# A change to a kernel

A Trainium2 kernel in Tile for eight cores. Each change is traced through the code before it is run; then its result is given, and at the end why.

## The inputs

From the reference program:

~~~python
kernel_name = 'mk_recurrent_d1_jaxref_r4_062429'
_drawn_inputs = setup_float32
def setup_float32(seed: int=0):
    np.random.seed(seed)
    _w = jnp.asarray
    def _L0_attn_setup():
        import jax, jax.numpy as jnp
        import numpy as np
        DIM = 256
        NUM_HEADS = 16
        DIM_HEAD = DIM // NUM_HEADS
        NORM = DIM_HEAD ** (-0.5)
        key = jax.random.key(0)
        k0, k1, k2, k3 = jax.random.split(key, 4)
        B, N = (2, 512)
        x = jax.random.normal(k0, (B, N, DIM), dtype=jnp.float32)
        Wq = jax.random.normal(k1, (NUM_HEADS, DIM_HEAD, DIM_HEAD), dtype=jnp.float32) * DIM_HEAD ** (-0.5)
        Wp = jax.random.normal(k2, (DIM, DIM), dtype=jnp.float32) * DIM ** (-0.5)
        bp = jax.random.normal(k3, (DIM,), dtype=jnp.float32) * 0.01
        return {'x': x, 'Wq': Wq, 'Wp': Wp, 'bp': bp}
    _L0_attn_in = _L0_attn_setup()
    def _L0_ffn_setup():
        import jax, jax.numpy as jnp
        import numpy as np
        import math
        BETA = 0.9
        THRESHOLD = 1.0
        NUM_STEPS = 5
        ALPHA = 2.0
        @jax.custom_vjp
        def spike_fn(u):
            return (u > 0).astype(u.dtype)
        def _spike_fwd(u):
            return (spike_fn(u), u)
        def _spike_bwd(u, g):
            s = jnp.pi / 2.0 * ALPHA * u
            return (g * (ALPHA / 2.0) / (1.0 + s * s),)
        spike_fn.defvjp(_spike_fwd, _spike_bwd)
        key = jax.random.key(0)
        k1, k2, k3 = jax.random.split(key, 3)
        n_embd = 256
        x = jax.random.normal(k1, (4, 512, n_embd), dtype=jnp.float32)
        W_fc = jax.random.normal(k2, (4 * n_embd, n_embd), dtype=jnp.float32) / math.sqrt(n_embd)
        W_proj = jax.random.normal(k3, (n_embd, 4 * n_embd), dtype=jnp.float32) / math.sqrt(4 * n_embd)
        return {'x': x, 'W_fc': W_fc, 'W_proj': W_proj}
    _L0_ffn_in = _L0_ffn_setup()
    _d = {'L0_attn_x': _L0_attn_in['x'], 'L0_attn_Wq': _L0_attn_in['Wq'], 'L0_attn_Wp': _L0_attn_in['Wp'], 'L0_attn_bp': _L0_attn_in['bp'], 'L0_ffn_W_fc': _L0_ffn_in['W_fc'], 'L0_ffn_W_proj': _L0_ffn_in['W_proj']}
    _x0 = _d['L0_attn_x']
    _d['L0_attn_x'] = jax.random.normal(jax.random.fold_in(jax.random.key(0), 1), (16, 1024, 256), dtype=_x0.dtype)
    del _x0
    return _d
def setup_float32(seed=0):
    import zlib
    import numpy as np
    out = dict(_drawn_inputs(seed))
    spreads = {}
    factors = {'L0_attn_bp': 8.0}
    for name, (base, spread) in spreads.items():
        noise = np.random.default_rng([zlib.crc32(name.encode()), seed]).standard_normal(out[name].shape)
        drawn = base * np.exp(spread * noise) if base else spread * noise
        out[name] = jnp.asarray(drawn.astype(out[name].dtype))
    for name, factor in factors.items():
        out[name] = (out[name] * factor).astype(out[name].dtype)
    return out
def setup_inputs():
    return {k: jnp.asarray(v).astype(jnp.bfloat16) for k, v in setup_float32(0).items()}
~~~

## The kernel

This version passes the check below.

~~~python
import concourse.bass as bass
from concourse import mybir
from concourse.masks import make_identity
A = mybir.ActivationFunctionType
O = mybir.AluOpType
BF = mybir.dt.bfloat16
F32 = mybir.dt.float32
I32 = mybir.dt.int32
CHUNKS = [(0, 0, 512), (0, 512, 512), (1, 0, 512), (1, 512, 256), (1, 768, 128), (1, 896, 128)]
def input_shard_spec():
    return {"L0_attn_x": (("core_a", "core_b", "hbm"), None, None)}
def kernel(tc, ins, outs):
    nc = tc.nc
    x, wq, wp, bp = ins["L0_attn_x"], ins["L0_attn_Wq"], ins["L0_attn_Wp"], ins["L0_attn_bp"]
    wfc, wpj = ins["L0_ffn_W_fc"], ins["L0_ffn_W_proj"]
    out = outs[0]
    PS = bass.MemoryType.PSUM
    with (
        nc.allow_low_precision(reason="bf16 operands of matmuls"),
        tc.tile_pool(name="one", bufs=1) as one,
        tc.tile_pool(name="work", bufs=2) as work,
        tc.tile_pool(name="ep", bufs=5) as ep,
        tc.tile_pool(name="ps_s", bufs=2, space=PS) as ps_s,
        tc.tile_pool(name="ps_o", bufs=1, space=PS) as ps_o,
        tc.tile_pool(name="ps_m", bufs=1, space=PS) as ps_m,
    ):
        xs = one.tile([128, 2, 8, 256], BF, name="xs")
        xv = [x[b, :, :].rearrange("(p j) d -> p j d", j=8) for b in range(2)]
        wq_s = one.tile([128, 2, 16], BF, name="wq_s")
        nc.sync.dma_start(out=xs[:, 0, 0:4, :], in_=xv[0][:, 0:4, :])
        nc.scalar.dma_start(out=xs[:, 0, 4:8, :], in_=xv[0][:, 4:8, :])
        nc.gpsimd.dma_start(out=wq_s[:], in_=wq[:, :, :].rearrange("(a h) e d -> (h e) a d", a=2))
        nc.sync.dma_start(out=xs[:, 1], in_=xv[1])
        wfc_s = one.tile([128, 8, 256], BF, name="wfc_s")
        nc.sync.dma_start(out=wfc_s[:], in_=wfc[:, :].rearrange("(c p) d -> p c d", p=128))
        wpj_s = one.tile([128, 2, 1024], BF, name="wpj_s")
        nc.sync.dma_start(out=wpj_s[:], in_=wpj[:, :].rearrange("(c p) f -> p c f", p=128))
        wp_s = one.tile([128, 2, 256], BF, name="wp_s")
        nc.sync.dma_start(out=wp_s[:], in_=wp[:, :].rearrange("(c p) d -> p c d", p=128))
        bp_s = one.tile([1, 256], BF, name="bp_s")
        nc.sync.dma_start(out=bp_s[:], in_=bp[:].unsqueeze(0))
        nc.scalar.preload_act_table(A.Exp)
        ident = one.tile([128, 128], BF, name="ident")
        make_identity(nc, ident[:])
        bmask = one.tile([128, 8, 16], BF, name="bmask")
        nc.gpsimd.memset(bmask[:], 1.0)
        nc.gpsimd.affine_select(out=bmask[:], in_=bmask[:], compare_op=O.is_ge, fill=0.0,
                                base=0, pattern=[[-16, 8], [0, 16]], channel_multiplier=1)
        nc.gpsimd.affine_select(out=bmask[:], in_=bmask[:], compare_op=O.is_ge, fill=0.0,
                                base=15, pattern=[[16, 8], [0, 16]], channel_multiplier=-1)
        wblk = one.tile([128, 4, 4, 32], BF, name="wblk")
        nc.gpsimd.memset(wblk[:], 0.0)
        sel = one.tile([128, 128], BF, name="sel")
        nc.gpsimd.memset(sel[:], 0.0)
        bias_k = one.tile([128, 1], F32, name="bias_k")
        for j in range(4):
            nc.gpsimd.memset(sel[32 * j:32 * j + 32, 32 * j + 16:32 * j + 17], -1.0)
            nc.gpsimd.memset(bias_k[32 * j:32 * j + 32, :], 1.0)
            nc.gpsimd.memset(bias_k[32 * j:32 * j + 16, :], 0.0)
        ones1 = one.tile([1, 128], BF, name="ones1")
        nc.gpsimd.memset(ones1[:], 1.0)
        va = one.tile([128, 2, 8, 16, 17], BF, name="va")
        nc.gpsimd.memset(va[:, :, :, :, 16:17], 1.0)
        def misc(shape, dt):
            return ps_m.tile(shape, dt, name="m", tag="m")
        wexp = one.tile([128, 2, 8, 16], BF, name="wexp")
        wv = one.tile([128, 2, 128], BF, name="wv")
        def build_wq():
            pw = misc([128, 2, 128], BF)
            for a in range(2):
                nc.gpsimd.tensor_tensor(out=wexp[:, a], in0=wq_s[:, a, :].unsqueeze(1).broadcast_to([128, 8, 16]), in1=bmask[:], op=O.mult)
                nc.tensor.transpose(pw[:, a, :], wexp[:, a].rearrange("p h d -> p (h d)"), ident[:])
            nc.scalar.copy(out=wv[:], in_=pw[:])
            for a in range(2):
                nc.gpsimd.tensor_copy(out=wblk[:, 2 * a:2 * a + 2, :, 0:16],
                                      in_=wv[:, a, :].rearrange("p (g h e) -> p g h e", g=2, h=4))
        xnt = one.tile([128, 2, 2, 1024], BF, name="xnt")
        def ln_stats(b, st):
            stats = work.tile([128, 8, 6], F32, name="stats")
            mv = work.tile([128, 8, 2], F32, name="mv")
            st["mv"] = mv
            for j in range(8):
                nc.vector.bn_stats(out=stats[:, j, :], in_=xs[:, b, j, :])
            for j in range(8):
                nc.vector.bn_aggr(out=mv[:, j, :], in_=stats[:, j, :])
        def ln_rstd(b, st):
            mv = st["mv"]
            v = work.tile([128, 8], F32, name="v")
            y = work.tile([128, 8], F32, name="rstd")
            nmr = work.tile([128, 8], F32, name="nmr")
            ii = work.tile([128, 8], I32, name="ii")
            tt = work.tile([128, 8], F32, name="tt")
            nc.vector.tensor_scalar(out=v[:], in0=mv[:, :, 1], scalar1=1e-5, scalar2=None, op0=O.add)
            nc.vector.tensor_scalar(out=ii[:], in0=v[:].bitcast(I32), scalar1=1, scalar2=None, op0=O.logical_shift_right)
            nc.vector.tensor_scalar(out=y[:].bitcast(I32), in0=ii[:], scalar1=-1.0, scalar2=float(0x5F3759DF), op0=O.mult, op1=O.add)
            for _ in range(3):
                nc.vector.tensor_tensor(out=tt[:], in0=y[:], in1=y[:], op=O.mult)
                nc.vector.tensor_tensor(out=tt[:], in0=tt[:], in1=v[:], op=O.mult)
                nc.vector.tensor_scalar(out=tt[:], in0=tt[:], scalar1=-0.5, scalar2=1.5, op0=O.mult, op1=O.add)
                nc.vector.tensor_tensor(out=y[:], in0=y[:], in1=tt[:], op=O.mult)
            nc.vector.scalar_tensor_tensor(out=nmr[:], in0=mv[:, :, 0], scalar=-1.0, in1=y[:], op0=O.mult, op1=O.mult)
            st["rstd"], st["nmr"] = y, nmr
            st["xn"] = work.tile([128, 8, 256], BF, name="xn")
        def ln_apply(b, st, js, eng):
            for j in js:
                if eng is nc.scalar:
                    nc.scalar.activation(st["xn"][:, j, :], xs[:, b, j, :], A.Identity, scale=st["rstd"][:, j:j + 1], bias=st["nmr"][:, j:j + 1])
                else:
                    eng.tensor_scalar(out=st["xn"][:, j, :], in0=xs[:, b, j, :], scalar1=st["mv"][:, j, 0:1], scalar2=st["rstd"][:, j:j + 1],
                                      op0=O.subtract, op1=O.mult)
        def ln_transpose(b, st, a, ps, eng):
            for j in range(8):
                nc.tensor.transpose(ps[:, j, :], st["xn"][:, j, 128 * a:128 * a + 128], ident[:])
            if eng is nc.scalar:
                nc.scalar.copy(out=xnt[:, b, a, :], in_=ps.rearrange("p j t -> p (j t)"))
            else:
                nc.vector.tensor_copy(out=xnt[:, b, a, :], in_=ps.rearrange("p j t -> p (j t)"))
        kt = one.tile([128, 2, 4, 1024], BF, name="kt")
        qt = one.tile([128, 2, 4, 1024], BF, name="qt")
        def proj_k(b, g, c, eng, ps=None):
            cs = slice(512 * c, 512 * c + 512)
            pk = ps if ps is not None else misc([128, 512], F32)[:]
            nc.tensor.matmul(pk, lhsT=wblk[:, g].rearrange("p h e -> p (h e)"), rhs=xnt[:, b, g // 2, cs], start=True, stop=True)
            if eng is nc.scalar:
                nc.scalar.activation(kt[:, b, g, cs], pk, A.Identity, bias=bias_k[:])
            else:
                nc.vector.tensor_scalar(out=kt[:, b, g, cs], in0=pk, scalar1=bias_k[:], scalar2=None, op0=O.add)
        def proj_q(b, g, c, eng, ps=None, sqe=None):
            cs = slice(512 * c, 512 * c + 512)
            sq = work.tile([128, 512], BF, name="sq")
            (sqe or nc.gpsimd).tensor_tensor(out=sq[:], in0=kt[:, b, g, cs], in1=kt[:, b, g, cs], op=O.mult)
            pq = ps if ps is not None else misc([128, 512], F32)[:]
            nc.tensor.matmul(pq, lhsT=wblk[:, g].rearrange("p h e -> p (h e)"), rhs=xnt[:, b, g // 2, cs], start=True, stop=False)
            nc.tensor.matmul(pq, lhsT=sel[:], rhs=sq[:], start=False, stop=True)
            if eng is nc.scalar:
                nc.scalar.copy(out=qt[:, b, g, cs], in_=pq)
            else:
                nc.vector.tensor_copy(out=qt[:, b, g, cs], in_=pq)
        def proj_v(b, jj):
            pv = misc([128, 2, 256], F32)
            for k in range(2):
                for a in range(2):
                    j = 2 * jj + k
                    nc.tensor.matmul(pv[:, k, 128 * a:128 * a + 128], lhsT=xnt[:, b, a, 128 * j:128 * j + 128], rhs=wv[:, a, :], start=True, stop=True)
            nc.vector.tensor_copy(out=va[:, b, 2 * jj:2 * jj + 2, :, 0:16], in_=pv[:].rearrange("p k (h e) -> p k h e", h=16))
        wfct = one.tile([128, 2, 1024], BF, name="wfct")
        wpjt = one.tile([128, 8, 256], BF, name="wpjt")
        wpt = one.tile([128, 2, 256], BF, name="wpt")
        def load_wfc(a):
            pt = misc([128, 8, 128], BF)
            for c in range(8):
                nc.tensor.transpose(pt[:, c, :], wfc_s[:, c, 128 * a:128 * a + 128], ident[:])
            nc.vector.tensor_copy(out=wfct[:, a, :], in_=pt[:].rearrange("p c f -> p (c f)"))
        def load_wpj(a):
            pt = misc([128, 8, 128], BF)
            for c in range(8):
                nc.tensor.transpose(pt[:, c, :], wpj_s[:, a, 128 * c:128 * c + 128], ident[:])
            nc.vector.tensor_copy(out=wpjt[:, :, 128 * a:128 * a + 128], in_=pt[:])
        def load_wp():
            pt = misc([128, 2, 2, 128], BF)
            for a in range(2):
                for c in range(2):
                    nc.tensor.transpose(pt[:, a, c, :], wp_s[:, c, 128 * a:128 * a + 128], ident[:])
            nc.vector.tensor_copy(out=wpt[:], in_=pt[:].rearrange("p a c d -> p a (c d)"))
        gate = one.tile([128, 16, 256], BF, name="gate")
        fst = {}
        def ffn_fc(b, c, f):
            if f == 0:
                fst["h"] = work.tile([128, 8, 512], BF, name="h")
            h = fst["h"]
            ph = misc([128, 512], F32)
            for a in range(2):
                nc.tensor.matmul(ph[:], lhsT=wfct[:, a, 128 * f:128 * f + 128], rhs=xnt[:, b, a, 512 * c:512 * c + 512], start=(a == 0), stop=(a == 1))
            r = work.tile([128, 512], F32, name="r")
            nc.vector.tensor_scalar(out=r[:], in0=ph[:], scalar1=0.0, scalar2=None, op0=O.max)
            nc.gpsimd.tensor_tensor(out=h[:, f, :], in0=r[:], in1=r[:], op=O.mult)
        def ffn_y(b, c, k):
            h = fst["h"]
            py = misc([128, 2, 256], F32)
            for i in range(2):
                for f in range(8):
                    nc.tensor.matmul(py[:, i, :], lhsT=h[:, f, 128 * (2 * k + i):128 * (2 * k + i) + 128], rhs=wpjt[:, f, :], start=(f == 0), stop=(f == 7))
            y = work.tile([128, 512], F32, name="y")
            nc.vector.tensor_copy(out=y[:], in_=py[:].rearrange("p a d -> p (a d)"))
            cnt = work.tile([128, 512], BF, name="cnt")
            nc.vector.tensor_scalar(out=cnt[:], in0=y[:], scalar1=1.0, scalar2=None, op0=O.is_gt)
            fst["y"], fst["mem"], fst["cnt"] = y, y, cnt
        def ffn_step():
            y, mem, cnt = fst["y"], fst["mem"], fst["cnt"]
            u = work.tile([128, 512], F32, name="u")
            nc.vector.scalar_tensor_tensor(out=u[:], in0=mem[:], scalar=0.9, in1=y[:], op0=O.mult, op1=O.add)
            nxt = work.tile([128, 512], F32, name="mem")
            nc.vector.scalar_tensor_tensor(out=nxt[:], in0=mem[:], scalar=1.0, in1=u[:], op0=O.is_gt, op1=O.subtract, reverse1=True)
            nc.vector.scalar_tensor_tensor(out=cnt[:], in0=nxt[:], scalar=1.0, in1=cnt[:], op0=O.is_gt, op1=O.add)
            fst["mem"] = nxt
        def ffn_gate(b, c, k):
            cnt = fst["cnt"]
            th = work.tile([128, 512], BF, name="th")
            nc.scalar.activation(th[:], cnt[:], A.Tanh, scale=0.1)
            t0 = b * 8 + 4 * c + 2 * k
            nc.vector.scalar_tensor_tensor(out=gate[:, t0:t0 + 2, :].rearrange("p a d -> p (a d)"), in0=th[:], scalar=1.0, in1=cnt[:], op0=O.add, op1=O.mult)
        state = {}
        def finish_group(ch, gs):
            b, t0, w = ch
            nt, ng = w // 128, len(gs)
            po = state.pop("po")
            rn = state["rn"]
            rc = work.tile([128, nt, 4 * ng], F32, name="rc")
            nc.vector.reciprocal(out=rc[:], in_=po[:, :, :, 16])
            nc.vector.tensor_tensor(out=rn[:, :, 64 * gs[0]:64 * gs[0] + 64 * ng].rearrange("p n (h e) -> p n h e", e=16), in0=po[:, :, :, 0:16],
                                    in1=rc[:].unsqueeze(3).broadcast_to([128, nt, 4 * ng, 16]), op=O.mult)
            if gs[-1] == 3:
                finish_chunk(ch)
        def finish_chunk(ch):
            b, t0, w = ch
            nt = w // 128
            last = ch == CHUNKS[-1]
            rn = state.pop("rn")
            j0 = t0 // 128
            mine = work.tile([128, nt, 256], BF, name="mine")
            kk = min(nt, 2)
            for k in range(0, nt, kk):
                pr = misc([128, 2, kk, 128], BF)
                for a in range(2):
                    for n in range(kk):
                        nc.tensor.transpose(pr[:, a, n, :], rn[:, k + n, 128 * a:128 * a + 128], ident[:])
                rt = work.tile([128, 2, kk * 128], BF, name="rt")
                nc.vector.tensor_copy(out=rt[:], in_=pr[:].rearrange("p a n t -> p a (n t)"))
                py = misc([128, kk, 256], F32)
                for n in range(kk):
                    for a in range(2):
                        nc.tensor.matmul(py[:, n, :], lhsT=rt[:, a, 128 * n:128 * n + 128], rhs=wpt[:, a, :], start=(a == 0), stop=False)
                    nc.tensor.matmul(py[:, n, :], lhsT=ones1[:], rhs=bp_s[:], start=False, stop=True)
                sg = work.tile([128, kk, 256], F32, name="sg")
                j = j0 + k
                nc.vector.scalar_tensor_tensor(out=sg[:], in0=py[:], scalar=0.1, in1=gate[:, b * 8 + j:b * 8 + j + kk, :], op0=O.mult, op1=O.mult)
                nc.vector.tensor_tensor(out=mine[:, k:k + kk, :], in0=sg[:], in1=xs[:, b, j:j + kk, :], op=O.add)
            every = work.tile([128, 8, nt * 256], BF, name="every")
            with tc.collective(replica_groups=[list(range(8))], shared_outs=[every[:]], sems=1) as cc:
                (recv,) = cc.sems
                inc = cc.remote_dma_broadcast_einops(every[:], mine[:].rearrange("p n d -> p (n d)"), remote_sem=recv, repeat="R p f -> S p R f")
                cc.wait_inc(recv, inc, acquire=[every[:]])
            ov = out[:, :, :].rearrange("(r b) (p j) d -> b p r j d", b=2, j=8)[b]
            for r in range(8):
                eng = nc.scalar if last and r % 2 else nc.sync
                eng.dma_start(out=ov[:, r, j0:j0 + nt, :], in_=every[:, r, :].rearrange("p (j d) -> p j d", d=256))
        units = []
        for ch in CHUNKS:
            nm = 512 // ch[2]
            units += [(ch, g, m, nm, h) for g in range(4) for m in range(0, 8, nm) for h in range(4)]
        tiles = [units[i:i + 3] for i in range(0, len(units), 3)]
        def scores(tl):
            st = ps_s.tile([128, 1536], F32, name="st", tag="s")
            for k in range(max(u[3] for u in tl)):
                for i, ((b, t0, w), g, m, nm, h) in enumerate(tl):
                    if k < nm:
                        o = 512 * i + w * k
                        nc.tensor.matmul(st[:, o:o + w], lhsT=kt[32 * h:32 * h + 32, b, g, 128 * (m + k):128 * (m + k) + 128],
                                         rhs=qt[32 * h:32 * h + 32, b, g, t0:t0 + w], start=True, stop=True)
            e = ep.tile([128, 1536], BF, name="e")
            n = 512 * len(tl)
            nc.scalar.activation(e[:, :n], st[:, :n], A.Exp, scale=4.0)
            return e
        def pv_matmuls(tl, e):
            for i, (ch, g, m, nm, h) in enumerate(tl):
                b, t0, w = ch
                nt = w // 128
                ng = 4 // nt
                gl = g % ng
                first = m == 0 and h == 0 and gl == 0
                if first:
                    state["po"] = ps_o.tile([128, nt, 4 * ng, 17], F32, name="po")
                    if g == 0:
                        state["rn"] = work.tile([128, nt, 256], BF, name="rn")
                po = state["po"]
                for k in range(nm):
                    for n in range(nt):
                        o = 512 * i + w * k + 128 * n
                        nc.tensor.matmul(po[:, n, 4 * gl + h, :], lhsT=e[:, o:o + 128], rhs=va[:, b, m + k, 4 * g + h, :],
                                         start=(first and k == 0 and n == 0), stop=(m + k == 7), skip_group_check=True)
                if m + nm == 8 and h == 3 and gl == ng - 1:
                    finish_group(ch, list(range(g - ng + 1, g + 1)))
        st0, st1 = {}, {}
        build_wq()
        ln_stats(0, st0)
        ln_rstd(0, st0)
        ln_apply(0, st0, [0, 3, 6], nc.vector)
        ln_apply(0, st0, [1, 4, 7], nc.scalar)
        ln_apply(0, st0, [2, 5], nc.gpsimd)
        pt0 = ps_s.tile([128, 8, 128], BF, name="pt0", tag="s")
        ln_transpose(0, st0, 0, pt0[:], nc.vector)
        ph0 = ps_s.tile([128, 3, 512], F32, name="ph0", tag="s")
        proj_k(0, 0, 0, nc.scalar, ps=ph0[:, 0, :])
        proj_k(0, 0, 1, nc.vector, ps=ph0[:, 1, :])
        proj_q(0, 0, 0, nc.vector, ps=ph0[:, 2, :], sqe=nc.vector)
        bg = []
        def put(t, f, *a):
            bg.append((t, f, a))
        put(0, lambda: ln_transpose(0, st0, 1, misc([128, 8, 128], BF)[:], nc.vector))
        for jj in range(4):
            put(0, proj_v, 0, jj)
        put(3, proj_q, 0, 0, 1, nc.vector)
        t = 4
        for g in range(1, 4):
            for c in range(2):
                put(t, proj_k, 0, g, c, nc.vector)
                t += 1
            for c in range(2):
                put(t, proj_q, 0, g, c, nc.vector)
                t += 1
        for f in (load_wfc, load_wpj):
            for a in range(2):
                put(t, f, a)
                t += 1
        put(t, load_wp)
        t += 1
        def put_ffn(t, b, c, dt):
            for f in range(8):
                put(t, ffn_fc, b, c, f)
                t += dt
            for k in range(2):
                put(t, ffn_y, b, c, k)
                for _ in range(4):
                    put(t, ffn_step)
                    t += 1
                put(t, ffn_gate, b, c, k)
            return t
        t = put_ffn(t, 0, 0, 1)
        t += 2
        put(t, ln_stats, 1, st1)
        put(t + 3, ln_rstd, 1, st1)
        put(t + 4, ln_apply, 1, st1, range(0, 4), nc.vector)
        put(t + 5, ln_apply, 1, st1, range(4, 8), nc.vector)
        for a in range(2):
            put(t + 6 + a, lambda a=a: ln_transpose(1, st1, a, misc([128, 8, 128], BF)[:], nc.vector))
        t += 8
        t = put_ffn(t, 0, 1, 1)
        for jj in range(4):
            put(t, proj_v, 1, jj)
            t += 1
        for g in range(4):
            for c in range(2):
                put(t, proj_k, 1, g, c, nc.vector)
                t += 1
            for c in range(2):
                put(t, proj_q, 1, g, c, nc.vector)
                t += 1
        t = put_ffn(t, 1, 0, 2)
        t = put_ffn(t, 1, 1, 2)
        prev = None
        k = 0
        for i, tl in enumerate(tiles):
            e = scores(tl)
            if prev is not None:
                pv_matmuls(*prev)
            while k < len(bg) and bg[k][0] <= i:
                bg[k][1](*bg[k][2])
                k += 1
            prev = (tl, e)
        assert k == len(bg), (k, len(bg), t)
        pv_matmuls(*prev)
~~~

## The check

Each version is built for the chip and then run in the instruction-level simulator with its race detector on. The run must end, and the outputs must be finite and agree with the reference within bounds. A version can fail by a data race, a semaphore race, a deadlock, NaN or inf, wrong values, a read of memory that it has not written, or a refusal by the build. The simulator fills memory that was never written with NaN and refuses most reads of bytes that still belong to an earlier tile. Tile gives a tile its slot at its first write; tiles of one tag take their slots in the order in which the code first writes them, while other ready work may be reordered; a deadlock over slots is found when the kernel is built.

## Change 1, to the kernel above

~~~diff
--- before.py
+++ after.py
@@ -19,7 +19,7 @@
         nc.allow_low_precision(reason="bf16 operands of matmuls"),
         tc.tile_pool(name="one", bufs=1) as one,
         tc.tile_pool(name="work", bufs=2) as work,
-        tc.tile_pool(name="ep", bufs=5) as ep,
+        tc.tile_pool(name="ep", bufs=6) as ep,
         tc.tile_pool(name="ps_s", bufs=2, space=PS) as ps_s,
         tc.tile_pool(name="ps_o", bufs=1, space=PS) as ps_o,
         tc.tile_pool(name="ps_m", bufs=1, space=PS) as ps_m,
@@ -299,15 +299,13 @@
         put(0, lambda: ln_transpose(0, st0, 1, misc([128, 8, 128], BF)[:], nc.vector))
         for jj in range(4):
             put(0, proj_v, 0, jj)
-        put(3, proj_q, 0, 0, 1, nc.vector)
-        t = 4
+        t = 2
         for g in range(1, 4):
             for c in range(2):
                 put(t, proj_k, 0, g, c, nc.vector)
                 t += 1
-            for c in range(2):
-                put(t, proj_q, 0, g, c, nc.vector)
-                t += 1
+            put(t, proj_q, 0, g, 0, nc.vector)
+            t += 1
         for f in (load_wfc, load_wpj):
             for a in range(2):
                 put(t, f, a)
@@ -326,7 +324,9 @@
                 put(t, ffn_gate, b, c, k)
             return t
         t = put_ffn(t, 0, 0, 1)
-        t += 2
+        for g in range(4):
+            put(t, proj_q, 0, g, 1, nc.vector)
+            t += 1
         put(t, ln_stats, 1, st1)
         put(t + 3, ln_rstd, 1, st1)
         put(t + 4, ln_apply, 1, st1, range(0, 4), nc.vector)
@@ -347,15 +347,16 @@
                 t += 1
         t = put_ffn(t, 1, 0, 2)
         t = put_ffn(t, 1, 1, 2)
-        prev = None
+        es = [scores(tiles[0]), scores(tiles[1])]
         k = 0
+        while bg[k][0] < 1:
+            bg[k][1](*bg[k][2])
+            k += 1
         for i, tl in enumerate(tiles):
-            e = scores(tl)
-            if prev is not None:
-                pv_matmuls(*prev)
+            if i + 2 < len(tiles):
+                es.append(scores(tiles[i + 2]))
+            pv_matmuls(tl, es[i])
             while k < len(bg) and bg[k][0] <= i:
                 bg[k][1](*bg[k][2])
                 k += 1
-            prev = (tl, e)
         assert k == len(bg), (k, len(bg), t)
-        pv_matmuls(*prev)
~~~

### Trace

1. The hunks in order.
 - `ep` goes from 5 to 6 slots (SBUF, tag `e`, [128, 1536] BF).
 - `proj_q(0,0,1)` at trip 3 is removed, `t` starts at 2, and the loop over g=1..3 queues only `proj_q(0,g,0)`. Touched: `qt[:,0,g,512:1024]`, tags `sq` and `m`.
 - After the first `put_ffn`, four `proj_q(0,g,1)` replace `t += 2`.
 - The main loop becomes `es = [scores(tiles[0]), scores(tiles[1])]`, a prelude that drains entries below 1, then scores two tiles ahead of `pv_matmuls`. Touched: tag `s` (two slots of three PSUM banks), tag `e`, `va`, `po`.

2. Space. The `ep` growth is 3072 bytes per partition.
 - Pool `one` holds about 88,256 bytes: `kt` and `qt` 16,384 each, `va` 8704, `xs`, `xnt` and `gate` 8192 each, the rest smaller.
 - One set of `work` is about 47,072 (`every` 16,384, `h` 8192, `xn` 4096), doubled to 94,144.
 - `ep` is 6 × 3072 = 18,432.
 - The sum is about 200,832. The Trainium skill's SBUF page gives about 208 KiB usable, so some 12,000 bytes remain before small padding.
 - PSUM is unchanged: 2×3 + 1 + 1 = 8 banks.

3. The new clock of the background list.
 - Entries at 0: `ln_transpose(0,..,1,..)`, then four `proj_v`.
 - g=1: `proj_k` at 2 and 3, `proj_q` c=0 at 4. g=2: 5, 6, 7. g=3: 8, 9, 10.
 - `load_wfc` at 11 and 12, `load_wpj` at 13 and 14, `load_wp` at 15.
 - `put_ffn(16,0,0,1)`: `ffn_fc` 16..23, first `ffn_gate` at 28, second at 32.
 - Late `proj_q(0,g,1)` at 32, 33, 34, 35, leaving t=36.
 - `ln_stats` 36, `ln_rstd` 39, `ln_apply` 40 and 41, transposes 42 and 43.
 - `put_ffn(44,0,1,1)`: gates at 56 and 60. `proj_v(1,..)` 60..63. Projections of b=1 64..79.
 - `put_ffn(80,1,0,2)`: gates 100 and 104. `put_ffn(104,1,1,2)`: gates 124 and 128.
 The times never decrease, so the front test `bg[k][0] <= i` holds back no due entry.

4. Are `qt` and `kt` always written before the earlier scores read them? Units are 128 for each of the first three chunks, then 64, 32 and 32, 512 in all, giving 171 tiles.
 - Tiles 0 and 1 are units 0..5, g=0, m=0 and 1. They read `kt[:,0,0,0:256]` and `qt[:,0,0,0:512]`, both written by the `ph0` calls ahead of `es`.
 - The keys of g=0 in columns 512:1024 also come from `proj_k(0,0,1,...)` there.
 - g=1 begins at unit 32, tile 10, whose scores are emitted at i=8; its writers ran at 2..4.
 - g=2 begins in tile 21, emitted at i=19; writers 5..7. g=3 begins in tile 32, emitted at i=30; writers 8..10.
 Chunk 0 takes only query columns 0:512, so the deferred half is not needed there.

5. The deferred half, `qt[:,0,g,512:1024]`, is first read by chunk 1. Unit 128 lies in tile 42 (units 126, 127, 128), and the look-ahead emits it at i=40, before that trip's background work. `proj_q(0,0,1)` was emitted at i=32 and g=3's at i=35. Its operands stand: `kt[:,0,g,512:1024]` from trips 3, 6 and 9 or the prologue, and `xnt[:,0]`. The margin is five trips.

6. Batch 1 is the next boundary. Unit 256 is in tile 85, emitted at i=83. All `proj_k` and `proj_q` of b=1 are emitted by trip 79, after the `xnt[:,1]` transposes at 42 and 43. These precede the read.

7. Does `pv_matmuls` read `va` too soon? It now runs for tile 0 at i=0, ahead of that trip's `while`. The prelude `while bg[k][0] < 1` first runs the a=1 transpose and all four `proj_v(0,jj)`; it stops at the entry of time 2. Thus `va[:,0,0:8,:,0:16]` is written first, and column 16 comes from the memset. For b=1, `proj_v` at 60..63 precedes tile 85's product at i=85.

8. `gate` and `wpt` against `finish_chunk`, now emitted one trip earlier than before.
 - Chunk 0 ends at unit 127, tile 42, i=42; gates 0..3 were complete at 28 and 32, `wpt` at 15.
 - Chunk 1 ends in tile 85; gates at 56 and 60.
 - Chunk 2 ends in tile 127; gates at 100 and 104.
 - Chunk 3 ends in tile 149; its j=4,5 gate is at 124.
 - Chunks 4 and 5 end in tiles 159 and 170; the last gate is at 128.
 Every producer comes first.

9. Can the two-ahead scores lock the slots of tag `s`? First writes go `pt0`, `ph0`, scores 0, scores 1, scores 2. Scores 0 needs the `pt0` copy done; scores 1 needs the three `ph0` evacuations. Scores 2 needs only exp of tile 0, which writes `e` and waits on no later matmul. In trip i the order is scores i+2, then PV i; the exp of tile i depends on neither PV i nor that trip's background. No back edge appears.

10. Slots of `e`: at scores i+2, tiles i and i+1 may be unread and older ones have their PV emitted earlier, so three of six are needed. Does `es`, which keeps all 171 Python handles, hold slots for ever? Releases hang on a tile's accessors, and `pt0` and `ph0` remain named to the end while their two `s` slots are handed on in code that passes. The list therefore pins nothing.

11. The single `m` slot: each background function fills and evacuates its tile before the next allocation. In the prelude, `ln_transpose` and `proj_v` evacuate on VectorE with no need of later PE work. `finish_chunk` likewise copies `pr` to `rt` before `py`. `po` still gets its first write after `finish_group` of the preceding group, and the `start` flag fires once per `po`; the Trainium skill's PSUM page says such a first matmul clears the whole bank's bits, so later columns overwrite then add.

12. Moved calls and rotating tags. The four `proj_q` at 32..35 use `sq` (two slots, each read by its own `sel` matmul) and stand between two FFN runs, so `fst` entries are untouched. GpSimd's square reads and writes SBUF only; the VectorE copy takes PSUM to SBUF.

13. Tail: i=168 emits scores 170; 169 and 170 skip by `i + 2 < len(tiles)`. `es[170]` exists and has two units, `n = 1024`, and PV reads only those. The last entry, 128, runs, so the assertion holds. The old trailing `pv_matmuls(*prev)` is covered by i=170.

14. Weighing: no fault was met. The riskiest new access is chunk 1's read of the deferred `qt` half at i=40, closed by `put(t, proj_q, 0, g, 1, nc.vector)` at trips 32..35. The forecast is that the version passes.

Verdict before the run: it passes the check (chance of passing: 95 in 100).

### Result

The version passed the check.

## Why change 1 passed

A near version read memory that it had not written, or went out of bounds:

~~~text
concourse.bass_interp.WorkerFailure: Worker process crashed during simulation: 1 (exit code 1), 2 (exit code 1), 3 (exit code 1), 4 (exit code 1), 5 (exit code 1), 6 (exit code 1), 7 (exit code 1), 8 (exit code 1)
Worker 1 raised RuntimeError: Attempt to read data for sbuf tensor va_155 (id: 18) accessed memory that's partially uninitialized
(The other workers' errors are in this exception's `raised`, and on stderr.)
~~~

From that version to this one:

~~~diff
--- before.py
+++ after.py
@@ -300,13 +300,11 @@
         for jj in range(4):
             put(0, proj_v, 0, jj)
-        put(3, proj_q, 0, 0, 1, nc.vector)
-        t = 4
+        t = 2
         for g in range(1, 4):
             for c in range(2):
                 put(t, proj_k, 0, g, c, nc.vector)
                 t += 1
-            for c in range(2):
-                put(t, proj_q, 0, g, c, nc.vector)
-                t += 1
+            put(t, proj_q, 0, g, 0, nc.vector)
+            t += 1
         for f in (load_wfc, load_wpj):
             for a in range(2):
@@ -327,5 +325,7 @@
             return t
         t = put_ffn(t, 0, 0, 1)
-        t += 2
+        for g in range(4):
+            put(t, proj_q, 0, g, 1, nc.vector)
+            t += 1
         put(t, ln_stats, 1, st1)
         put(t + 3, ln_rstd, 1, st1)
@@ -350,4 +350,7 @@
         es = [scores(tiles[0]), scores(tiles[1])]
         k = 0
+        while bg[k][0] < 1:
+            bg[k][1](*bg[k][2])
+            k += 1
         for i, tl in enumerate(tiles):
             if i + 2 < len(tiles):
~~~

The weak point is the product of tile 0. The new loop calls `pv_matmuls(tl, es[i])` at i=0, ahead of that trip's `while` over `bg`, and its matmuls take `va[:, b, m + k, 4 * g + h, :]` as operand. Only column 16 of that slice exists from the start, by `nc.gpsimd.memset(va[:, :, :, :, 16:17], 1.0)`. Columns 0:16 come from `proj_v`, which is queued at time 0.

The prelude `while bg[k][0] < 1` runs the a=1 transpose and the four `proj_v(0, jj)` calls first, so all of batch 0's `va` is written before that product.

The near version has the same two-ahead loop without those three lines. Its first product was written before any `proj_v`, so Tile saw no earlier write of columns 0:16 to wait for. The message fits: `va_155` "partially uninitialized" is a tensor with its ones column filled and the rest not. The message does not name the reading matmul, but tile 0's product is the only reader of `va` written ahead of the four `proj_v(0, jj)` calls.

The rule comes from the code: a read follows only writes written ahead of it. In the kernel before the change, `if prev is not None` skipped the product at i=0, so `proj_v` ran in that trip, before the first product at i=1.

On a chip. No chip run of this version is shown, and a pass in the simulator leaves that open.

The trace in hindsight. The forecast was right, and step 7 decided it: it placed the prelude before tile 0's product and named column 16 as the memset's. The near run bears out exactly that read.

Step 2 is false: "One set of `work` is about 47,072". The printed shapes give 47,584, doubled 95,168; pool `one` sums to 88,132 and `ep` to 18,432, so the total is 201,732 before padding, not "about 200,832". About 11,100 bytes remain, so the finding stands.

Step 14 called the `qt` read at i=40 "the riskiest new access"; the near run shows it was the `va` read at i=0. The recounted trips, tiles and gates in steps 3 to 6, 8 and 13 hold. The pass settles the slot doubts of steps 9 and 10 for the build.

To carry over. When a software pipeline's consumer is moved ahead of the background work in the same trip, check the first trip: each operand's writer must already have been called, and a partly preset tile such as `va` does not count as written.
